# A change to a kernel

A Trainium2 kernel in raw Bass. Each change is traced through the code before it is run; then its result is given, and at the end why.

## The inputs

From the reference program:

~~~python
kernel_name = 'mk_xattn_seq_d1_seqx_r4_ef9d15'
~~~

The reference program's inputs, by name, type and shape:

~~~text
x: float32 [4, 512, 512]
ctx_2048: float32 [4, 64, 512]
L0_xattn_ln1_scale: float32 [512]
L0_xattn_ln1_offset: float32 [512]
L0_xattn_wq1: float32 [512, 2048]
L0_xattn_bq1: float32 [2048]
L0_xattn_wk1: float32 [512, 2048]
L0_xattn_bk1: float32 [2048]
L0_xattn_wv1: float32 [512, 2048]
L0_xattn_bv1: float32 [2048]
L0_xattn_wo1: float32 [2048, 512]
L0_xattn_bo1: float32 [512]
L0_xattn_bias_k1: float32 [1, 1, 16, 128]
L0_xattn_bias_v1: float32 [1, 1, 16, 128]
L0_xattn_ln2_scale: float32 [512]
L0_xattn_ln2_offset: float32 [512]
L0_xattn_wq2: float32 [512, 2048]
L0_xattn_bq2: float32 [2048]
L0_xattn_wk2: float32 [512, 2048]
L0_xattn_bk2: float32 [2048]
L0_xattn_wv2: float32 [512, 2048]
L0_xattn_bv2: float32 [2048]
L0_xattn_wo2: float32 [2048, 512]
L0_xattn_bo2: float32 [512]
L0_xattn_bias_k2: float32 [1, 1, 16, 128]
L0_xattn_bias_v2: float32 [1, 1, 16, 128]
L0_xattn_ln_mlp_scale: float32 [512]
L0_xattn_ln_mlp_offset: float32 [512]
L0_xattn_w_fc1: float32 [512, 2048]
L0_xattn_b_fc1: float32 [2048]
L0_xattn_w_fc2: float32 [2048, 512]
L0_xattn_b_fc2: float32 [512]
~~~

## The kernel

This version passes the check below. Parts that the changes do not touch are left out, as marked.

~~~python
import concourse.bass as bass
from concourse import mybir
from contextlib import ExitStack
F32 = mybir.dt.float32
F16 = mybir.dt.float16
U32 = mybir.dt.uint32
ALU = mybir.AluOpType
ACT = mybir.ActivationFunctionType
AX = mybir.AxisListType
RMAX = bass.bass_isa.ReduceOp.max
P = 128
B, Q, S, D, H, K, F = 4, 512, 64, 512, 16, 128, 2048
LAYERS = 2
C = D // P
TPB = Q // P
T = B * TPB
HS = H * S
BS = B * S
J = H // 2
G = 2
GH = H // G
FC = F // P
BLK = 512
EPS = 1e-5
QK_SCALE = float(K) ** -0.5
TOP = 2.0 ** 14
XTOP = 2.0 ** 11
LN_MAX = 23.0
EXP_MASK = 0x7F800000
WPARTS = 4
WB = FC // WPARTS
MLP_AHEAD = 3
# ... lines 33 to 38 stand in the diff
V_MLP_O = V_MLP_S + C
V_BFC1 = V_MLP_O + C
V_ALL = V_BFC1 + FC
R_BO, R_BFC2, R_LNO, R_MLP_S, R_MLP_O = 0, LAYERS, LAYERS + 1, 2 * LAYERS + 1, 2 * LAYERS + 2
WK, WQ, WV, WO = range(4)
def program(nc, x_d, ctx_d, w_d, vec_d, rows_d, w12_d, y_d):
    with ExitStack() as ctx:
        def sb(name, shape, dt=F32):
            return ctx.enter_context(nc.sbuf_tensor(name, shape, dt))
        def sem(name):
            return ctx.enter_context(nc.semaphore(name))
        mreg = sb("mreg", [P, H, 1024])
        vreg = sb("vreg", [P, B, J, BLK])
        x = sb("x", [P, T, D])
        qk_bias = sb("qk_bias", [P, B, HS])
        ls = sb("ls", [P, 2, HS])
# ... lines 55 to 57 left out
        hT = sb("hT", [P, 2, 2 * C, P], F16)
        xh = sb("xh", [P, D])
        xs = sb("xs", [P, 2, D], F16)
        crow = sb("crow", [P, D])
# ... lines 62 to 64 left out
        ones = sb("ones", [P, 1])
# ... lines 66 to 79 left out
        mw = sb("mw", [P, FC])
        lm = sb("lm", [P, 24])
        gm = sb("gm", [P, 24])
        msc = sb("msc", [P, G, C])
        up = sb("up", [P, 8])
        dn = sb("dn", [P, 8])
        dn_l = sb("dn_l", [P, G])
# ... lines 87 to 89 left out
        UP_M, UP_VW, UP_H, UP_W1, UP_W2, UP_G = 0, 2, 3, 4, 5, 6
        def gm_layer(l):
            return 8 + 8 * l
        m16 = mreg[:].rearrange("p h n -> p (h n)").bitcast(F16).rearrange(
            "p (h b c a s) -> p h b c a s", h=H, b=B, c=C, a=2)
        mblk = mreg[:].rearrange("p h (u n) -> p (h u) n", u=2)
        mblk16 = mreg[:].rearrange("p h n -> p (h n)").bitcast(F16).rearrange("p (k a n) -> p k a n", a=2, n=BLK)
        v16 = vreg[:].rearrange("p b j n -> p (b j n)").bitcast(F16).rearrange(
            "p (b j a n) -> p b j a n", b=B, j=J, a=2)
        vblk = vreg[:].rearrange("p b j n -> p (b j) n")
        vblk16 = vreg[:].rearrange("p b j n -> p (b j n)").bitcast(F16).rearrange("p (k a n) -> p k a n", a=2, n=BLK)
        cT = ls[:, 0].rearrange("p (c s) -> p c s", c=C)
        look = ls[:, 1].rearrange("p (s n) -> p s n", s=2)
        ctemp = ph[:].rearrange("p a n -> p (a n)").bitcast(F32).rearrange("p (s n) -> p s n", s=2)
        orow = qk_bias[:, 0, GH * S:]
# ... lines 105 to 108 left out
        def xh_m(m):
            return vblk[:, 6] if m < TPB else xh[:]
        def xs_m(m):
            return vblk16[:, 7] if m < TPB else xs[:]
        def k_at(h):
            return mreg[:, h, BLK:BLK + BS]
        def wk_at(h):
            return mreg[:, h, 0:BLK]
# ... lines 117 to 120 left out
        def v_at(h):
            return vreg[:, 1, h // 2, (h % 2) * BS:(h % 2 + 1) * BS]
        def mlp_rows_at(b):
            flat = vblk16[:, 0:4] if b == 0 else mblk16[:, W2_AT + FC + 4 * (b - 1):W2_AT + FC + 4 * b]
            return flat.rearrange("p k a n -> p (k a n)").rearrange("p (q e t) -> p q e t", q=TPB, e=2 * C)
        pairs = [ctx.enter_context(nc.psum_tensor(f"pair{s}", [P, 2 * BLK], F32)) for s in range(2)]
        kvp = [ctx.enter_context(nc.psum_tensor(f"kvp{s}", [P, BLK], F32)) for s in range(2)]
        acc = [ctx.enter_context(nc.psum_tensor(f"acc{s}", [P, BLK], F32)) for s in range(2)]
        vw_bank = [kvp[0][:], kvp[1][:], acc[0][:], acc[1][:], pairs[0][:, 0:BLK], pairs[0][:, BLK:2 * BLK]]
# ... lines 130 to 136 stand in the diff
        s_x = [sem(f"s_x{b}") for b in range(B)]
        s_wk = [sem(f"s_wk{j}") for j in range(J)]
        s_wq = [sem(f"s_wq{j}") for j in range(J)]
        s_wv = [sem(f"s_wv{j}") for j in range(J)]
        s_wo = [sem(f"s_wo{j}") for j in range(J)]
        s_w1 = [sem(f"s_w1_{k}") for k in range(WPARTS)]
        s_w2 = [sem(f"s_w2_{k}") for k in range(WPARTS)]
        s_look = [sem(f"s_look{k}") for k in range(2)]
        s_hT = [sem(f"s_hT{k}") for k in range(2)]
# ... lines 146 to 156 left out
        s_kv = sem("s_kv")
# ... lines 158 to 161 left out
        s_qkb = sem("s_qkb")
# ... lines 163 to 165 left out
        s_mlo = sem("s_mlo")
        s_ctemp = sem("s_ctemp")
        s_csum = sem("s_csum")
        s_crowmm = sem("s_crowmm")
        s_crow = sem("s_crow")
        s_vwsc = sem("s_vwsc")
        s_vwmm = sem("s_vwmm")
        s_vhi = sem("s_vhi")
        s_vlo = sem("s_vlo")
# ... lines 175 to 191 left out
        s_L = sem("s_L")
        s_ls = sem("s_ls")
# ... lines 194 to 201 left out
        s_phi = sem("s_phi")
        s_plo = sem("s_plo")
# ... lines 204 to 217 left out
        def pair_no(l, phase, j):
            return 2 * J * l + J * phase + j
        ATT = T * LAYERS
        def turned(eng, n):
            eng.wait_ge(s_hT[n % 2], 16 * (n // 2 + 1))
        def turned_m(eng, m):
            eng.wait_ge(s_hm[m // TPB], 16 * (m % TPB + 1))
        def w1_no(f):
            return f if f < MLP_AHEAD else 2 * f - MLP_AHEAD + 1
        def w2_no(f):
            return MLP_AHEAD + 2 * f if f <= FC - MLP_AHEAD else FC + f
        w_order = sorted([(w1_no(f), 0, f) for f in range(FC)] + [(w2_no(f), 1, f) for f in range(FC)])
# ... lines 230 to 234 left out
        def late_blocks(f):
            return range(2 * (f + MLP_AHEAD), min(2 * (f + MLP_AHEAD + 1), 2 * FC))
        @block.sync
        def _(sp):
            x_v = x_d.rearrange("(i p) d -> p i d", p=P)
            y_v = y_d.rearrange("(i p) d -> p i d", p=P)
            def w_src(l, kind, j):
                return w_d[l, kind, 2 * j:2 * j + 2].rearrange("h p n -> p h n")
            def load_wk(l, j):
                sp.dma_start(mreg[:, 2 * j:2 * j + 2, 0:BLK], w_src(l, WK, j)).then_inc(s_wk[j], 16)
            def load_wq(l, j):
                sp.dma_start(vreg[:, 0:2, j, :], w_src(l, WQ, j)).then_inc(s_wq[j], 16)
            def load_wv(l, j):
                sp.wait_ge(s_mlo, 2 * (H * l + 2 * j + 2))
                sp.dma_start(vreg[:, 0:2, j, :], w_src(l, WV, j)).then_inc(s_wv[j], 16)
            def load_wo(l, j):
                sp.dma_start(vreg[:, 2:4, j, :], w_src(l, WO, j)).then_inc(s_wo[j], 16)
            def load_x(b):
                sp.dma_start(x[:, b * TPB:(b + 1) * TPB, :], x_v[:, b * TPB:(b + 1) * TPB, :]).then_inc(s_x[b], 16)
            def load_orow(l):
                sp.dma_start(orow, rows_d[R_LNO + l:R_LNO + l + 1, :].to_broadcast([P, D])).then_inc(s_orow, 16)
            def load_look(l, n):
                if FC * l + n >= 2:
                    sp.wait_ge(s_lookmag, FC * l + n - 1)
                at = (l * FC + n) * BLK
                sp.dma_start(look[:, n % 2], w12_d[:, at:at + BLK]).then_inc(s_look[n % 2], 16)
            def turn_rows(n):
                sp.wait_ge(s_xlo, n + 1)
                if n >= 2:
                    sp.wait_ge(s_L, 2 * (n - 1))
                sp.dma_start_transpose(hT[:, n % 2], xs[:].rearrange("p a d -> p (a d)")).then_inc(s_hT[n % 2], 16)
            def turn_mlp(m):
                sp.wait_ge(s_mxlo, m + 1)
                b, q = divmod(m, TPB)
                sp.dma_start_transpose(mlp_rows_at(b)[:, q], xs_m(m).rearrange("p a d -> p (a d)")).then_inc(s_hm[b], 16)
            def turn_hi(n):
                sp.wait_ge(s_phi, n + 1)
                if n >= 2:
                    sp.wait_ge(s_pv, n - 1)
                sp.dma_start_transpose(pt_hi[:, n % 2], ph[:, 0]).then_inc(s_pthi[n % 2], 16)
            def turn_lo(n):
                sp.wait_ge(s_plo, n + 1)
# ... lines 277 to 285 stand in the diff
            for j in range(2, J):
                load_wk(0, j)
                load_wq(0, j - 1)
            load_wq(0, J - 1)
            sp.wait_ge(s_acc0, 1)
            sp.dma_start(crow[0:1, :], rows_d[R_BO:R_BO + 1, :]).then_inc(s_row, 16)
            load_x(0)
            for j in range(J):
                load_wo(0, j)
            for l in range(LAYERS):
# ... lines 296 to 301 left out
                for n in range(J + 2, FC):
# ... lines 303 to 310 left out
                last = l == LAYERS - 1
                for i in range(1, T):
# ... lines 313 to 316 left out
                    if not last and i == T - 1:
                        sp.dma_start(cT, ctx_d.rearrange("p (c s) -> p c s", c=C)).then_inc(s_ctx, 16)
                    if i + 2 < T:
                        turn_rows(base + i + 2)
                    if last:
                        if i == 6:
                            sp.wait_ge(s_pv, base + TPB)
                            sp.dma_start(srow_m, rows_d[R_MLP_S:R_MLP_S + 1, :].to_broadcast([P, D])).then_inc(s_mrow, 16)
                            sp.dma_start(orow_m, rows_d[R_MLP_O:R_MLP_O + 1, :].to_broadcast([P, D])).then_inc(s_mrow, 16)
                        if i >= 8 and i % 2 == 0:
                            turn_mlp((i - 8) // 2)
                        for n in range(WPARTS):
                            if i == 10 + n + n // 2:
                                sp.wait_ge(s_pv, base + 2 * TPB + TPB * (n // 2))
                                at = W1_AT + n * WB
                                sp.dma_start(vblk[:, at:at + WB, :].rearrange("p k n -> p (k n)"),
                                             w12_d[:, n * WB * BLK:(n + 1) * WB * BLK]).then_inc(s_w1[n], 16)
                        if i == 15:
                            sp.wait_ge(s_xc, ATT)
                            sp.dma_start(crow[:], rows_d[R_BFC2:R_BFC2 + 1, :].to_broadcast([P, D])).then_inc(s_row, 16)
                    else:
                        if i == 8:
                            sp.wait_ge(s_L, 2 * (base + 2 * TPB))
                            sp.wait_ge(s_ls, 2 * (base + 2 * TPB))
# ... lines 341 to 343 left out
                        if i >= 9:
                            sp.wait_ge(s_pv, base + 2 * TPB)
                            load_wq(l + 1, i - 9)
                if not last:
# ... lines 348 to 351 left out
                    sp.dma_start(crow[0:1, :], rows_d[R_BO + l + 1:R_BO + l + 2, :]).then_inc(s_row, 16)
# ... lines 353 to 355 left out
                else:
                    sp.wait_ge(s_L, 2 * (base + T))
                    for n in range(WPARTS):
# ... lines 359 to 362 left out
                        src = w12_d[:, FC * BLK + n * WB * BLK:FC * BLK + (n + 1) * WB * BLK]
                        sp.dma_start(mblk[:, at:at + WB, :].rearrange("p k n -> p (k n)"), src).then_inc(s_w2[n], 16)
            for b in range(B):
                if b + 1 < B:
                    for q in range(TPB):
                        turn_mlp(TPB * (b + 1) + q)
                for q in range(TPB):
                    i = TPB * b + q
# ... lines 371 to 374 left out
        def _(pool):
            g = nc.gpsimd
            g.memset(neg_half[:], -0.5)
            g.memset(ones[:], 1.0).then_inc(s_const, 1)
# ... lines 379 to 390 left out
            def rstd_mlp(m):
                pool.wait_ge(s_mmv, m + 1)
                g.tensor_scalar(ve_m[:], mv_m[:, 1:2], EPS, XTOP ** -2, ALU.add, ALU.mult).then_inc(s_mve, 1)
                pool.wait_ge(s_mve, m + 1)
                g.tensor_tensor(rstd_m[:], ve_m[:], neg_half[:], ALU.pow).then_inc(s_mrstd, 1)
# ... lines 396 to 404 left out
            def add_crow(n):
                pool.wait_ge(s_xh, n + 1)
                pool.wait_ge(s_crow, n // T + 1)
                g.tensor_tensor(x[:, n % T, :], x[:, n % T, :], crow[:], ALU.add).then_inc(s_xc, 1)
            def add_crow_mlp(m):
                pool.wait_ge(s_mxh, m + 1)
                pool.wait_ge(s_row, 16 * (LAYERS + 1))
                g.tensor_tensor(x[:, m, :], x[:, m, :], crow[:], ALU.add).then_inc(s_mxc, 1)
            def normalise(n):
                pool.wait_ge(s_rc, n + 1)
                v = ls[:, n % 2].rearrange("p (h s) -> p h s", h=H)
                g.tensor_tensor(v, v, tot[:, n % 2, :].unsqueeze(2).to_broadcast([P, H, S]), ALU.mult).then_inc(s_prob, 1)
            def crow_part(l, h):
                pool.wait_ge(s_wo[h // 2], 16 * (l + 1))
# ... lines 419 to 421 left out
                if h:
                    pool.wait_ge(s_csum, H * l + h)
                else:
                    pool.wait_ge(s_row, 16 * (l + 1))
                g.tensor_tensor(crow[:], crow[:], ctemp[:, h % 2], ALU.add).then_inc(s_csum, 1)
            for l in range(LAYERS):
# ... lines 428 to 430 left out
                g.memset(crow[:], 0.0).then_inc(s_acc0, 1)
# ... lines 432 to 455 left out
                for i in range(2, T):
# ... lines 457 to 465 left out
                        lo_mlp(q - 1)
                    normalise(base + i)
                    if late and q < TPB:
                        if i % 2 == 0:
                            rstd_mlp(q)
                        else:
                            affine_mlp(q)
# ... lines 473 to 492 stand in the diff
                    if b + 1 < B and f >= 12:
                        add_crow_mlp(TPB * (b + 1) + f - 12)
        @block.scalar
        def _(act):
            a = nc.scalar
            def kv_evict(l, phase, j):
                u = pair_no(l, phase, j)
                act.wait_ge(s_kvmm, u + 1)
                for hh in range(2):
                    h = 2 * j + hh
                    dst = v_at(h) if phase else k_at(h)
                    last = a.activation(dst, kvp[j % 2][:, hh * BS:(hh + 1) * BS], ACT.Identity,
                                        bias=kvb[:, l, phase, h:h + 1])
                last.then_inc(s_kv, 1)
            def m_head(l, h):
                n = H * l + h
                act.wait_ge(s_qkbmm, n + 1)
                if h == GH:
                    act.wait_ge(s_bq, H * (l + 1))
                a.activation(qk_bias[:, :, h * S:(h + 1) * S], acc[h % 2][:, 0:BS].rearrange("p (b s) -> p b s", b=B),
                             ACT.Copy, scale=QK_SCALE).then_inc(s_qkb, 1)
                act.wait_ge(s_mmm, n + 1)
                act.wait_ge(s_msc, G * l + h // GH + 1)
                for c in range(C):
                    last = a.activation(m16[:, h, :, c, 0, :],
                                        pairs[h % 2][:, c * BS:(c + 1) * BS].rearrange("p (b s) -> p b s", b=B),
                                        ACT.Copy, scale=msc[:, h // GH, c:c + 1])
                    if c % 2:
                        last.then_inc(s_mhi, 1)
            def rows_hi(n):
                act.wait_ge(s_xh, n + 1)
                if n:
                    turned(act, n - 1)
                a.activation(xs[:, 0], xh[:], ACT.Copy).then_inc(s_xhi, 1)
            def hi_mlp(m):
                act.wait_ge(s_mxa, m + 1)
                if m == TPB:
                    turned(act, ATT - 1)
                if m:
                    turned_m(act, m - 1)
                a.activation(xs_m(m)[:, 0], xh_m(m), ACT.Copy).then_inc(s_mxhi, 1)
            def w_hi(k):
                landed, src, dst, col = w_block(k)
                act.wait_ge(landed, 16)
                if k == 0:
                    act.wait_ge(s_mxlo, TPB)
                    turned_m(act, TPB - 1)
                _, second, f = w_order[k]
# ... lines 541 to 551 stand in the diff
                act.wait_ge(s_ntop, n + 1)
                a.activation(etop[:, slot], ntop[:, slot], ACT.Exp).then_inc(s_etop, 1)
                for h in range(H):
                    at = slice(h * S, (h + 1) * S)
                    last = a.activation(ls[:, slot, at], ls[:, slot, at], ACT.Exp, bias=ntop[:, slot, h:h + 1])
                last.then_inc(s_exp, 1)
            def probs_hi(n):
                act.wait_ge(s_prob, n + 1)
# ... lines 560 to 568 stand in the diff
                if l == 0:
                    act.wait_ge(s_kvb, 1)
                for j in range(J):
                    kv_evict(l, 0, j)
                for h in range(H):
                    m_head(l, h)
                for j in range(J):
                    kv_evict(l, 1, j)
                    if j == 3:
# ... lines 578 to 598 stand in the diff
                    probs_hi(base + i - 1)
                    exps(base + i)
                    if i + 2 < T:
                        rows_hi(base + i + 2)
                    if l == LAYERS - 1:
                        if i >= 8 and i % 2 == 0:
                            hi_mlp((i - 8) // 2)
                        if i == 15:
                            for k in range(MLP_AHEAD):
                                w_hi(k)
                probs_hi(base + T - 1)
# ... lines 610 to 617 stand in the diff
                    o = V_BFC1 + f
                    a.activation(g32[:, f % 2], kvp[f % 2][:], ACT.Gelu, scale=dn_f[:, 0:1],
                                 bias=vec[:, o:o + 1]).then_inc(s_gelu, 1)
                    if n == 0:
                        w_hi(MLP_AHEAD)
                    if n == 1:
                        w_hi(MLP_AHEAD + 1)
# ... lines 625 to 631 left out
        def _(dve):
# ... lines 633 to 639 left out
            def power(src, at, n=1):
# ... lines 641 to 643 left out
                link(v.reciprocal(up[:, at:at + n], p_ap))
                link(v.tensor_scalar(up[:, at:at + n], up[:, at:at + n], TOP, None, ALU.mult))
# ... lines 646 to 649 left out
            def k_mag(l, j):
                dve.wait_ge(s_kv, pair_no(l, 0, j) + 1)
                magnitude(mx[:, 0, 2 * j:2 * j + 2], mreg[:, 2 * j:2 * j + 2, BLK:BLK + BS])
# ... lines 653 to 655 left out
            def offset_bias(l, h):
# ... lines 657 to 660 left out
                v.tensor_tensor_reduce(qk_bias[:, 1 + h % (B - 1), GH * S:], wqv_at(h), orow, 1.0, vec[:, o:o + 1], ALU.mult, ALU.add,
                                       bq[:, h:h + 1]).then_inc(s_bq, 1)
            def m_max(l, grp):
                dve.wait_ge(s_mag, mags[0])
                at = gm_layer(l) + 2 * grp
                v.tensor_reduce(lm[:, at:at + 2], mx[:, :, grp * GH:(grp + 1) * GH], AX.X, ALU.max).then_inc(s_lm, 1)
            def m_scale(l, grp):
                at = gm_layer(l) + 2 * grp
                dve.wait_ge(s_gm, 2 + 3 * l + grp)
                link(v.tensor_scalar(bound[:, 0:1], gm[:, at:at + 1], gm[:, at + 1:at + 2], bound[:, 1 + l:2 + l],
                                     ALU.mult, ALU.mult))
                power(bound[:, 0:1], UP_M + grp)
                o = l * V_LAYER + V_LNS
                v.tensor_scalar(msc[:, grp], vec[:, o:o + C], up[:, UP_M + grp:UP_M + grp + 1], None,
                                ALU.mult).then_inc(s_msc, 1)
                dve.wait_ge(s_msc, G * l + grp + 1)
                link(v.tensor_scalar(dn_l[:, grp:grp + 1], dn[:, UP_M + grp:UP_M + grp + 1], QK_SCALE / XTOP, None,
                                     ALU.mult))
            def m_lo_chunk(l, h, c):
                dve.wait_ge(s_mhi, 2 * (H * l + h) + c // 2 + 1)
                last = v.scalar_tensor_tensor(m16[:, h, :, c, 1, :],
                                              pairs[h % 2][:, c * BS:(c + 1) * BS].rearrange("p (b s) -> p b s", b=B),
                                              msc[:, h // GH, c:c + 1], m16[:, h, :, c, 0, :],
                                              ALU.mult, ALU.subtract)
                if c % 2:
                    last.then_inc(s_mlo, 1)
            def m_lo(l, h):
                for c in range(C):
# ... lines 689 to 694 left out
            def m_lo_and_scale(l, h, grp):
                at = gm_layer(l) + 2 * grp
                o = l * V_LAYER + V_LNS
                dn_g, up_g = dn[:, UP_M + grp:UP_M + grp + 1], up[:, UP_M + grp:UP_M + grp + 1]
                m_lo_chunk(l, h, 0)
                dve.wait_ge(s_gm, 2 + 3 * l + grp)
# ... lines 701 to 716 left out
                v.tensor_scalar(msc[:, grp], vec[:, o:o + C], up_g, None, ALU.mult).then_inc(s_msc, 1)
# ... lines 718 to 720 left out
                mark(v.tensor_scalar(dn_l[:, grp:grp + 1], dn_g, QK_SCALE / XTOP, None, ALU.mult))
                m_lo_chunk(l, h + 1, 3)
                marked()
                dve.wait_ge(s_msc, G * l + grp + 1)
            def look_mag(l, n):
                dve.wait_ge(s_look[n % 2], 16 * (FC // 2 * l + n // 2 + 1))
                v.tensor_reduce(mw[:, n:n + 1], look[:, n % 2], AX.X, ALU.max,
                                apply_absolute_value=True).then_inc(s_lookmag, 1)
            def row_stats(n):
                if n < T:
                    dve.wait_ge(s_x[n // TPB], 16)
                else:
                    dve.wait_ge(s_xr, n - T + 1)
                v.bn_stats(stats[:], x[:, n % T, :]).then_inc(s_bn, 1)
                dve.wait_ge(s_bn, n + 1)
                v.bn_aggr(mv[:], stats[:]).then_inc(s_mv, 1)
# ... lines 737 to 745 left out
                dve.wait_ge(s_mbn, m + 1)
                v.bn_aggr(mv_m[:], stats_m[:]).then_inc(s_mmv, 1)
            def norm_mlp(m):
                dve.wait_ge(s_mrstd, m + 1)
                if m == TPB:
                    dve.wait_ge(s_xlo, ATT)
                if m:
# ... lines 753 to 763 stand in the diff
                tile_logits(n, 1)
                tile_maxima(n)
            def tile_logits(n, grp):
                slot = n % 2
                b = n % T // TPB
# ... lines 769 to 774 stand in the diff
                slot = n % 2
                dve.wait_ge(s_ls, 2 * n + 2)
                v.tensor_reduce(top[:, slot], ls[:, slot].rearrange("p (h s) -> p h s", h=H), AX.X,
                                ALU.max).then_inc(s_top, 1)
                dve.wait_ge(s_top, n + 1)
                v.tensor_scalar(ntop[:, slot], top[:, slot], -1.0, 0.0, ALU.mult, ALU.min).then_inc(s_ntop, 1)
            def tile_sums(n):
                slot = n % 2
                dve.wait_ge(s_exp, n + 1)
                v.tensor_reduce(tot[:, slot], ls[:, slot].rearrange("p (h s) -> p h s", h=H), AX.X,
                                ALU.add).then_inc(s_sum, 1)
                dve.wait_ge(s_sum, n + 1)
                dve.wait_ge(s_etop, n + 1)
                v.tensor_tensor(tot[:, slot], tot[:, slot], etop[:, slot], ALU.add).then_inc(s_tot, 1)
                dve.wait_ge(s_tot, n + 1)
                v.reciprocal(tot[:, slot], tot[:, slot]).then_inc(s_rc, 1)
            def probs_lo(n):
                dve.wait_ge(s_phi, n + 1)
                if n:
                    dve.wait_ge(s_ptlo, 16 * n)
                v.scalar_tensor_tensor(ph[:, 1], ls[:, n % 2], TOP, ph[:, 0], ALU.mult,
                                       ALU.subtract).then_inc(s_plo, 1)
            def tile_out(n):
                dve.wait_ge(s_pv, n + 1)
                dve.wait_ge(s_xc, n + 1)
                v.scalar_tensor_tensor(x[:, n % T, :], acc[n % 2][:], dn_vw[:, 0:1], x[:, n % T, :],
                                       ALU.mult, ALU.add).then_inc(s_xr, 1)
            def w_lo(k):
                landed, src, dst, col = w_block(k)
                dve.wait_ge(s_whi, k + 1)
                v.scalar_tensor_tensor(dst[:, 1], src, up[:, col:col + 1], dst[:, 0], ALU.mult,
                                       ALU.subtract).then_inc(s_wlo, 1)
            dve.wait_ge(s_vec, 16)
            for l in range(LAYERS):
                o = l * V_LAYER
                last = v.tensor_tensor(kvb[:, l], vec[:, o + V_BK:o + V_BK + 2 * H].rearrange("p (a h) -> p a h", a=2),
                                       vec[:, o + V_BIASK:o + V_BIASK + 2 * H].rearrange("p (a h) -> p a h", a=2),
                                       ALU.subtract)
            last.then_inc(s_kvb, 1)
            for k, (o, n) in enumerate(((V_LNS, C), (V_LAYER + V_LNS, C), (V_MLP_S, C), (V_MLP_O, C), (V_BFC1, FC))):
                last = v.tensor_reduce(lm[:, k:k + 1], vec[:, o:o + n], AX.X, ALU.max, apply_absolute_value=True)
            last.then_inc(s_lm, 1)
# ... lines 817 to 820 left out
            for l in range(LAYERS):
                base = T * l
                last_layer = l == LAYERS - 1
                for j in range(J):
                    if l and j == 1:
                        probs_lo(base - 1)
# ... lines 827 to 837 left out
                        m_scale(l, 0)
                m_max(l, 1)
                for h in range(H):
                    if h < 2:
                        m_lo(l, h)
                        offset_bias(l, H - 2 + h)
                    elif h == GH - 2:
# ... lines 845 to 852 stand in the diff
                    if j == 3:
                        norm_rows(base)
                        row_stats(base + 1)
                    if j == 5:
                        norm_rows(base + 1)
# ... lines 858 to 866 stand in the diff
                dve.wait_ge(s_lookmag, FC * (l + 1))
                at = gm_layer(l) + 4
# ... lines 869 to 902 stand in the diff
                    if i + 3 < T:
                        row_stats(base + i + 3)
                    tile_out(base + i - 2)
                    if last_layer and i == 7:
                        dve.wait_ge(s_mrow, 32)
                        link(v.tensor_scalar(srow_m, srow_m, up[:, UP_H:UP_H + 1], 1.0 / XTOP, ALU.mult, ALU.mult))
                        v.tensor_scalar(orow_m, orow_m, up[:, UP_H:UP_H + 1], None,
                                        ALU.mult).then_inc(s_mlpsc, 1)
                    if late and q < TPB:
# ... lines 912 to 915 left out
                    tile_sums(base + i)
# ... lines 917 to 931 left out
            probs_lo(ATT - 1)
            tile_out(ATT - 2)
            w_lo(MLP_AHEAD)
            def g_lo(n):
                slot = n % 2
                dve.wait_ge(s_ghi, n + 1)
                v.scalar_tensor_tensor(gh[:, slot, 1], g32[:, slot], up[:, UP_G:UP_G + 1], gh[:, slot, 0],
                                       ALU.mult, ALU.subtract).then_inc(s_g, 1)
            def batch_out(b):
                for q in range(TPB):
                    i = TPB * b + q
                    if q < TPB - 1:
                        dve.wait_ge(s_fc2t, (TPB - 1) * b + q + 1)
                    else:
                        dve.wait_ge(s_fc2, FC * (b + 1))
                    dve.wait_ge(s_mxc, i + 1)
                    v.scalar_tensor_tensor(x[:, i, :], pairs[q // 2][:, (q % 2) * BLK:(q % 2 + 1) * BLK], dn_f[:, 1:2],
                                           x[:, i, :], ALU.mult, ALU.add).then_inc(s_y, 1)
# ... lines 950 to 957 stand in the diff
                        tile_out(ATT - 1)
                        w_lo(MLP_AHEAD + 1)
                        w_lo(MLP_AHEAD + 2)
# ... lines 961 to 972 stand in the diff
        def _(pe):
            t_ = nc.tensor
            def kv_pair(l, phase, j):
                u = pair_no(l, phase, j)
                if u:
                    pe.wait_ge((s_wv if phase else s_wk)[j], 16 * (l + 1) - (16 if phase == 0 and j == 0 else 0))
                if u >= 2:
                    pe.wait_ge(s_kv, u - 1)
# ... lines 981 to 991 stand in the diff
            def m_head(l, h):
                n = H * l + h
                pe.wait_ge(s_bq, n + 1)
                pe.wait_ge(s_kv, pair_no(l, 0, h // 2) + 1)
                if h >= 2:
                    pe.wait_ge(s_qkb, n - 1)
                elif l:
                    pe.wait_ge(s_xr, T * l)
                t_.matmul(acc[h % 2][:, 0:BS], bq[:, h:h + 1].to_broadcast([P, P]), k_at(h),
                          start=True, stop=True).then_inc(s_qkbmm, 1)
                pe.wait_ge(s_wq[h // 2], 16 * (l + 1))
                if h < 2 and l:
                    pe.wait_ge(s_ls, 2 * T * l)
                for c in range(C):
                    if h >= 2:
                        pe.wait_ge(s_mlo, 2 * (n - 2) + c // 2 + 1)
# ... lines 1008 to 1018 stand in the diff
                        pe.wait_ge(s_kv, pair_no(l, 1, J))
                    elif k < 4:
                        pe.wait_ge(s_qkb, H * (l + 1))
                    else:
                        pe.wait_ge(s_ls, 2 * (T * l + 1))
                    for par in range(2):
                        last = t_.matmul(vw_bank[k % VW_BANKS][par * S:(par + 1) * S, :],
                                         v_at(2 * j + par)[:, b * S:(b + 1) * S], wo_at(2 * j + par),
# ... lines 1027 to 1049 stand in the diff
                slot = n % 2
                pe.wait_ge(s_pthi[slot], 16 * (n // 2 + 1))
                if i == 0:
                    pe.wait_ge(s_vlo, B * J * (l + 1))
                elif i == 1:
                    pe.wait_ge(s_crow, l + 1)
                if n >= 2:
                    pe.wait_ge(s_xr, n - 1)
                for half, vhalves in ((0, (0, 1)), (1, (0,))):
                    if half:
                        pe.wait_ge(s_ptlo, 16 * (n + 1))
                    for j in range(J):
                        for vhalf in vhalves:
                            last = t_.matmul(acc[slot][:], pt_lo[:, j, :] if half else pt_hi[:, slot, j, :],
                                             v16[:, b, j, vhalf], start=(j == 0 and half + vhalf == 0),
                                             stop=(j == J - 1 and half == 1))
                last.then_inc(s_pv, 1)
            def fc1(b, f):
                n = FC * b + f
# ... lines 1069 to 1071 left out
                pe.wait_ge(s_hm[b], 16 * TPB)
                rows = mlp_rows_at(b)
                w = vblk16[:, W1_OUT + f]
                for c in range(C):
                    for whalf, half in ((0, 0), (0, 1), (1, 0)):
                        last = t_.matmul(kvp[f % 2][:], w[:, whalf, c * P:(c + 1) * P], rows[:, :, half * C + c, :],
                                         start=(c == 0 and whalf + half == 0), stop=(c == C - 1 and whalf == 1))
                last.then_inc(s_fc1, 1)
            def fc2(b, f):
                n = FC * b + f
                pe.wait_ge(s_g, n + 1)
                pe.wait_ge(s_wlo, w2_no(f) + 1)
                if n == 0:
                    pe.wait_ge(s_ls, 2 * ATT)
                w = mblk16[:, W2_OUT + f]
                for q in range(TPB):
                    if f == 0 and b:
                        pe.wait_ge(s_y, TPB * (b - 1) + q + 1)
                    for half, whalf in ((0, 0), (0, 1), (1, 0)):
                        last = t_.matmul(pairs[q // 2][:, (q % 2) * BLK:(q % 2 + 1) * BLK],
                                         gh[:, f % 2, half, q * P:(q + 1) * P], w[:, whalf],
                                         start=(f == 0 and half + whalf == 0), stop=(f == FC - 1 and half == 1))
                    if f == FC - 1 and q < TPB - 1:
                        last.then_inc(s_fc2t, 1)
                last.then_inc(s_fc2, 1)
            pe.wait_ge(s_const, 1)
            for l in range(LAYERS):
                base = T * l
                if l:
                    pe.wait_ge(s_ctx, 16 * l)
                for j in range(J):
                    if l and j == 2:
                        attend(base - 1)
                    kv_pair(l, 0, j)
                for h in range(H):
                    m_head(l, h)
# ... lines 1108 to 1124 stand in the diff
            fc1(0, 1)
            attend(ATT - 1)
            fc2(0, 0)
            for n in range(1, B * FC):
                if n + 1 < B * FC:
                    fc1((n + 1) // FC, (n + 1) % FC)
                fc2(n // FC, n % FC)
def kernel(**inputs):
# ... lines 1133 to 1138 left out
    def heads_in(m):
        return m.reshape(C, P, H, K).transpose(2, 1, 0, 3).reshape(H, P, C * K)
# ... lines 1141 to 1148 left out
    arrays = {
        "x": w["x"].reshape(B * Q, D),
        "ctxT": w["ctx_2048"].reshape(BS, C, P).transpose(2, 1, 0).reshape(P, C * BS),
# ... lines 1152 to 1155 left out
        "w12": np.concatenate([w["w_fc1"].reshape(C, P, FC, P).transpose(1, 2, 0, 3).reshape(P, FC * D),
                               w["w_fc2"].reshape(FC, P, D).transpose(1, 0, 2).reshape(P, FC * D)], axis=1),
# ... lines 1158 to 1165 left out
~~~

## The check

Each version is built for the chip and then run in the instruction-level simulator with its race detector on. The run must end, and the outputs must be finite and agree with the reference within bounds. A version can fail by a data race, a semaphore race, a deadlock, NaN or inf, wrong values, a read of memory that it has not written, or a refusal by the build. The simulator fills memory that was never written with NaN and refuses most reads of bytes that still belong to an earlier tile. The race detector takes semaphore waits and drains, with what follows from them, as order. Queue order serves between TensorE's matmuls and transposes, except in the row-tile case below; on another engine it does not order a compute instruction's write after an earlier compute instruction's read, whatever the distance. It also counts as data races, when nothing orders them, two engines on one PSUM bank and 32-partition quadrant, reads included; two matmuls from different row tiles of one tiling mode into one bank and quadrant; and two Pool instructions in which different Q7 cores both read or both write the same 16 partitions, the cores being counted from each operand's start partition. A wait on an engine's compute instruction covers its earlier compute instructions. Most reads of SBUF or PSUM bytes last written under another tensor's name are refused, padding included.

## Change 1, to the kernel above

~~~diff
--- before.py
+++ after.py
@@ -33,6 +33,7 @@
 W1_AT, W1_OUT = 8, 6
 W2_AT, W2_OUT = 2, 0
 VW_BANKS = 6
+M_LOOKS = 5
 V_BQ, V_BK, V_BV, V_BIASK, V_BIASV, V_LNS = 0, H, 2 * H, 3 * H, 4 * H, 5 * H
 V_LAYER = 5 * H + C
 V_MLP_S = LAYERS * V_LAYER
@@ -130,7 +131,7 @@
         s_vec = sem("s_vec")
         s_ctx = sem("s_ctx")
         s_ctx0 = [sem(f"s_ctx0_{c}") for c in range(C)]
-        s_wk0 = [sem(f"s_wk0_{h}") for h in range(2)]
+        s_wk0 = sem("s_wk0_1")
         s_orow = sem("s_orow")
         s_row = sem("s_row")
         s_mrow = sem("s_mrow")
@@ -277,9 +278,9 @@
                 if n >= 1:
                     sp.wait_ge(s_pv, n)
                 sp.dma_start_transpose(pt_lo[:], ph[:, 1]).then_inc(s_ptlo, 16)
-            for c in range(C // 2):
+            for c in range(C):
                 sp.dma_start(cT[:, c, :], ctx_d[:, c * BS:(c + 1) * BS]).then_inc(s_ctx0[c], 16)
-            sp.dma_start(mreg[:, 1, 0:BLK], w_d[0, WK, 1]).then_inc(s_wk0[1], 16)
+            sp.dma_start(mreg[:, 1, 0:BLK], w_d[0, WK, 1]).then_inc(s_wk0, 16)
             load_wk(0, 1)
             load_orow(0)
             load_wq(0, 0)
@@ -473,20 +474,19 @@
             for b in range(B):
                 for f in range(FC):
                     n = FC * b + f
-                    m = TPB * (b + 1) + f // 3
-                    more = b + 1 < B and f < 12
-                    if more and f % 3 == 2:
+                    e = f - 1 if b == 0 else f
+                    m = TPB * (b + 1) + e // 3
+                    more = b + 1 < B and 0 <= e < 12
+                    if more and e % 3 == 2:
                         lo_mlp(m)
                     pool.wait_ge(s_gelu, n + 1)
                     if n >= 2:
                         pool.wait_ge(s_fc2, n - 1)
                     g.tensor_scalar(gh[:, f % 2, 0], g32[:, f % 2], up[:, UP_G:UP_G + 1], 1.0,
                                     ALU.mult, ALU.mult).then_inc(s_ghi, 1)
-                    if more and f % 3 == 0 and n:
+                    if more and e % 3 == 0:
                         rstd_mlp(m)
-                    if more and f % 3 == 1:
-                        if n == 1:
-                            rstd_mlp(m)
+                    if more and e % 3 == 1:
                         affine_mlp(m)
                     if b == 0 and 8 <= f < 12:
                         add_crow_mlp(f - 8)
@@ -541,11 +541,11 @@
                 if f >= 2:
                     act.wait_ge(s_wlo, (w2_no if second else w1_no)(f - 2) + 1)
                 a.activation(dst[:, 0], src, ACT.Copy, scale=up[:, col:col + 1]).then_inc(s_whi, 1)
-            def vw_hi(l, j):
-                for b in range(B):
-                    k = B * (J * l + j) + b
-                    act.wait_ge(s_vwmm, k + 1 if b == 0 else B * (J * l + j + 1))
-                    a.activation(v16[:, b, j, 0], vw_bank[(B * j + b) % VW_BANKS], ACT.Copy,
+            def vw_hi(l, first, end):
+                for k in range(first, end):
+                    j, b = divmod(k, B)
+                    act.wait_ge(s_vwmm, B * (J * l + j) + (1 if b == 0 else B))
+                    a.activation(v16[:, b, j, 0], vw_bank[k % VW_BANKS], ACT.Copy,
                                  scale=up[:, UP_VW:UP_VW + 1]).then_inc(s_vhi, 1)
             def exps(n):
                 slot = n % 2
@@ -560,9 +560,8 @@
                 if n:
                     act.wait_ge(s_pthi[(n - 1) % 2], 16 * ((n - 1) // 2 + 1))
                 a.activation(ph[:, 0], ls[:, n % 2], ACT.Copy, scale=TOP).then_inc(s_phi, 1)
-            act.dma_start(mreg[:, 0, 0:BLK], w_d[0, WK, 0]).then_inc(s_wk0[0], 16)
-            for c in range(C // 2, C):
-                act.dma_start(cT[:, c, :], ctx_d[:, c * BS:(c + 1) * BS]).then_inc(s_ctx0[c], 16)
+            for c in range(C):
+                act.dma_start(mreg[:, 0, c * P:(c + 1) * P], w_d[0, WK, 0][:, c * P:(c + 1) * P]).then_inc(s_ctx0[c], 16)
             act.dma_start(vec[:], vec_d).then_inc(s_vec, 16)
             for l in range(LAYERS):
                 base = T * l
@@ -578,21 +577,18 @@
                         rows_hi(base)
                     if j == 5:
                         rows_hi(base + 1)
-                rows_hi(base + 2)
                 act.wait_ge(s_vwsc, l + 1)
                 act.wait_ge(s_csum, H * (l + 1))
-                vw_hi(l, 0)
+                vw_hi(l, 0, 3)
+                rows_hi(base + 2)
+                vw_hi(l, 3, 8)
                 exps(base)
-                vw_hi(l, 1)
+                vw_hi(l, 8, 17)
                 probs_hi(base)
-                vw_hi(l, 2)
-                vw_hi(l, 3)
-                vw_hi(l, 4)
+                vw_hi(l, 17, 21)
+                rows_hi(base + 3)
+                vw_hi(l, 21, B * J)
                 exps(base + 1)
-                vw_hi(l, 5)
-                rows_hi(base + 3)
-                vw_hi(l, 6)
-                vw_hi(l, 7)
                 act.wait_ge(s_crowmm, l + 1)
                 a.activation(crow[:], acc[1][:], ACT.Copy).then_inc(s_crow, 1)
                 for i in range(2, T):
@@ -610,8 +606,9 @@
             for b in range(B):
                 for f in range(FC):
                     n = FC * b + f
-                    if b + 1 < B and f < 12 and f % 3 == 2:
-                        hi_mlp(TPB * (b + 1) + f // 3)
+                    e = f - 1 if b == 0 else f
+                    if b + 1 < B and 0 <= e < 12 and e % 3 == 2:
+                        hi_mlp(TPB * (b + 1) + e // 3)
                     act.wait_ge(s_fc1, n + 1)
                     if n >= 2:
                         act.wait_ge(s_g, n - 1)
@@ -753,11 +750,11 @@
                     dve.wait_ge(s_mxlo, m)
                 v.tensor_scalar(xh_m(m), x[:, m, :], mv_m[:, 0:1], rstd_m[:, 0:1], ALU.subtract,
                                 ALU.mult).then_inc(s_mxh, 1)
-            def vw_lo(l, j):
-                for b in range(B):
-                    k = B * (J * l + j) + b
-                    dve.wait_ge(s_vhi, k + 1)
-                    v.scalar_tensor_tensor(v16[:, b, j, 1], vw_bank[(B * j + b) % VW_BANKS], up[:, UP_VW:UP_VW + 1],
+            def vw_lo(l, first, end):
+                for k in range(first, end):
+                    j, b = divmod(k, B)
+                    dve.wait_ge(s_vhi, B * J * l + k + 1)
+                    v.scalar_tensor_tensor(v16[:, b, j, 1], vw_bank[k % VW_BANKS], up[:, UP_VW:UP_VW + 1],
                                            v16[:, b, j, 0], ALU.mult, ALU.subtract).then_inc(s_vlo, 1)
             def tile_top(n):
                 tile_logits(n, 0)
@@ -769,6 +766,8 @@
                 at = slice(grp * BLK, (grp + 1) * BLK)
                 dve.wait_ge(s_L, 2 * n + grp + 1)
                 dve.wait_ge(s_qkb, H * (n // T + 1))
+                if n % T == 2:
+                    dve.wait_ge(s_plo, n - 1)
                 v.scalar_tensor_tensor(ls[:, slot, at], pairs[slot][:, at], dn_l[:, grp:grp + 1],
                                        qk_bias[:, b, at], ALU.mult, ALU.add).then_inc(s_ls, 1)
             def tile_maxima(n):
@@ -845,8 +844,10 @@
                         m_lo_and_scale(l, h, 1)
                     elif h != GH - 1:
                         m_lo(l, h)
-                    if h % 2:
-                        look_mag(l, h // 2)
+                    if h == 3:
+                        look_mag(l, 0)
+                    if h % 2 and h > GH:
+                        look_mag(l, (h - GH) // 2 + 1)
                 for j in range(J):
                     if j == 1:
                         row_stats(base)
@@ -858,9 +859,8 @@
                         row_stats(base + 2)
                     dve.wait_ge(s_wo[j], 16 * (l + 1))
                     magnitude(mx[:, 1, 2 * j:2 * j + 2], vreg[:, 2:4, j, :])
-                    if j < J // 2:
-                        look_mag(l, J + 2 * j)
-                        look_mag(l, J + 2 * j + 1)
+                    for n in range(M_LOOKS + 2 * j, min(M_LOOKS + 2 * j + 2, FC)):
+                        look_mag(l, n)
                     dve.wait_ge(s_kv, pair_no(l, 1, j) + 1)
                     magnitude(mx[:, 0, j:j + 1], vreg[:, 1, j, :])
                 dve.wait_ge(s_mag, mags[0])
@@ -869,34 +869,41 @@
                 v.tensor_reduce(lm[:, at:at + 1], mx[:, 0, 0:J], AX.X, ALU.max)
                 v.tensor_reduce(lm[:, at + 1:at + 2], mx[:, 1], AX.X, ALU.max)
                 v.tensor_reduce(lm[:, at + 2:at + 3], mw[:], AX.X, ALU.max).then_inc(s_lm, 1)
+                tile_logits(base, 0)
                 norm_rows(base + 2)
-                row_stats(base + 3)
-                tile_logits(base, 0)
                 dve.wait_ge(s_gm, 4 + 3 * l)
                 link(v.tensor_scalar(bound[:, 0:1], gm[:, at:at + 1], gm[:, at + 1:at + 2], float(K), ALU.mult, ALU.mult))
                 power(bound[:, 0:1], UP_VW)
                 v.tensor_scalar(dn_vw[:], dn[:, UP_VW:UP_VW + 1], 1.0 / TOP, None, ALU.mult).then_inc(s_vwsc, 1)
                 dve.wait_ge(s_vwsc, l + 1)
                 tile_logits(base, 1)
+                row_stats(base + 3)
+                vw_lo(l, 0, 5)
                 tile_maxima(base)
-                vw_lo(l, 0)
-                vw_lo(l, 1)
-                tile_sums(base)
-                vw_lo(l, 2)
-                vw_lo(l, 3)
-                probs_lo(base)
-                tile_top(base + 1)
-                vw_lo(l, 4)
+                vw_lo(l, 5, 7)
                 norm_rows(base + 3)
                 row_stats(base + 4)
-                vw_lo(l, 5)
-                tile_sums(base + 1)
-                vw_lo(l, 6)
-                vw_lo(l, 7)
+                vw_lo(l, 7, 8)
+                tile_sums(base)
+                vw_lo(l, 8, 16)
+                tile_logits(base + 1, 0)
+                vw_lo(l, 16, 21)
+                tile_logits(base + 1, 1)
+                vw_lo(l, 21, 29)
+                tile_maxima(base + 1)
+                vw_lo(l, 29, 30)
+                probs_lo(base)
+                vw_lo(l, 30, B * J)
                 for i in range(2, T):
                     late = last_layer and i >= 6
                     q = (i - 6) // 2
-                    tile_top(base + i)
+                    if i == 2:
+                        tile_logits(base + 2, 0)
+                        tile_logits(base + 2, 1)
+                        tile_sums(base + 1)
+                        tile_maxima(base + 2)
+                    else:
+                        tile_top(base + i)
                     probs_lo(base + i - 1)
                     if i + 2 < T:
                         norm_rows(base + i + 2)
@@ -950,8 +957,9 @@
             for b in range(B):
                 for f in range(FC):
                     n = FC * b + f
-                    m = TPB * (b + 1) + f // 3
-                    more = b + 1 < B and f < 12
+                    e = f - 1 if b == 0 else f
+                    m = TPB * (b + 1) + e // 3
+                    more = b + 1 < B and 0 <= e < 12
                     if n != 1:
                         g_lo(n)
                     if n == 0:
@@ -961,12 +969,12 @@
                         g_lo(1)
                     if b and f == 0:
                         batch_out(b - 1)
-                    if more and f % 3 == 0:
+                    if more and e % 3 == 0:
                         stats_mlp(m)
                     if b == 0:
                         for k in late_blocks(f):
                             w_lo(k)
-                    if more and f % 3 == 0:
+                    if more and e % 3 == 0:
                         norm_mlp(m)
             batch_out(B - 1)
         @block.tensor
@@ -981,11 +989,11 @@
                 for hh in range(2):
                     h = 2 * j + hh
                     w = wqv_at(h) if phase else wk_at(h)
-                    if u == 0:
-                        pe.wait_ge(s_wk0[hh], 16)
+                    if u == 0 and hh:
+                        pe.wait_ge(s_wk0, 16)
                     for c in range(C):
                         if u == 0 and hh == 0:
-                            pe.wait_ge(s_ctx0[c], 16)
+                            pe.wait_ge(s_ctx0[c], 32)
                         last = t_.matmul(kvp[j % 2][:, hh * BS:(hh + 1) * BS], w[:, c * P:(c + 1) * P], cT[:, c, :],
                                          start=(c == 0), stop=(c == C - 1))
                 last.then_inc(s_kvmm, 1)
@@ -1008,11 +1016,12 @@
                     last = t_.matmul(pairs[h % 2][:, c * BS:(c + 1) * BS], wqv_at(h)[:, c * P:(c + 1) * P], k_at(h),
                                      start=True, stop=True)
                 last.then_inc(s_mmm, 1)
-            def vw_pair(l, j):
-                pe.wait_ge(s_wo[j], 16 * (l + 1))
-                pe.wait_ge(s_kv, pair_no(l, 1, j) + 1)
-                for b in range(B):
-                    k = B * j + b
+            def vw(l, first, end):
+                for k in range(first, end):
+                    j, b = divmod(k, B)
+                    if b == 0:
+                        pe.wait_ge(s_wo[j], 16 * (l + 1))
+                        pe.wait_ge(s_kv, pair_no(l, 1, j) + 1)
                     if k >= VW_BANKS:
                         pe.wait_ge(s_vlo, B * J * l + k - VW_BANKS + 1)
                     elif k < 2:
@@ -1027,23 +1036,26 @@
                                          start=True, stop=True)
                     last.then_inc(s_vwmm, 1)
             def logits(n):
+                for grp in range(G):
+                    logits_of(n, grp)
+            def logits_of(n, grp):
                 l, i = divmod(n, T)
                 b = i // TPB
                 slot = n % 2
-                pe.wait_ge(s_hT[slot], 16 * (n // 2 + 1))
-                if i == 0:
-                    pe.wait_ge(s_mlo, 2 * H * (l + 1))
-                elif i == 2:
-                    pe.wait_ge(s_vlo, B * J * l + 30)
+                if grp == 0:
+                    pe.wait_ge(s_hT[slot], 16 * (n // 2 + 1))
+                    if i == 0:
+                        pe.wait_ge(s_mlo, 2 * H * (l + 1))
+                if i == 2:
+                    pe.wait_ge(s_vlo, B * J * l + 29 + grp)
                 if i >= 2:
-                    pe.wait_ge(s_ls, 2 * (n - 1))
-                for grp in range(G):
-                    for c in range(C):
-                        for half, mhalf in ((0, 0), (0, 1), (1, 0)):
-                            last = t_.matmul(pairs[slot][:, grp * BLK:(grp + 1) * BLK], hT[:, slot, half * C + c, :],
-                                             m16[:, grp * GH:(grp + 1) * GH, b, c, mhalf, :],
-                                             start=(c == 0 and half + mhalf == 0), stop=(c == C - 1 and half == 1))
-                    last.then_inc(s_L, 1)
+                    pe.wait_ge(s_ls, 2 * (n - 2) + grp + 1)
+                for c in range(C):
+                    for half, mhalf in ((0, 0), (0, 1), (1, 0)):
+                        last = t_.matmul(pairs[slot][:, grp * BLK:(grp + 1) * BLK], hT[:, slot, half * C + c, :],
+                                         m16[:, grp * GH:(grp + 1) * GH, b, c, mhalf, :],
+                                         start=(c == 0 and half + mhalf == 0), stop=(c == C - 1 and half == 1))
+                last.then_inc(s_L, 1)
             def attend(n):
                 l, i = divmod(n, T)
                 b = i // TPB
@@ -1108,17 +1120,16 @@
                 for j in range(J):
                     kv_pair(l, 1, j)
                 logits(base)
-                for j in range(J):
-                    if j == J // 2:
-                        logits(base + 1)
-                    vw_pair(l, j)
+                vw(l, 0, 8)
+                logits_of(base + 1, 0)
+                vw(l, 8, 13)
+                logits_of(base + 1, 1)
+                vw(l, 13, B * J)
+                pe.wait_ge(s_csum, H * (l + 1))
+                pe.wait_ge(s_vlo, B * J * l + 28)
+                t_.matmul(acc[1][:], ones[:, 0:1].to_broadcast([P, P]), crow[:], start=True, stop=True).then_inc(s_crowmm, 1)
                 for i in range(2, T):
                     logits(base + i)
-                    if i == 2:
-                        pe.wait_ge(s_csum, H * (l + 1))
-                        pe.wait_ge(s_vlo, B * J * l + 28)
-                        t_.matmul(acc[1][:], ones[:, 0:1].to_broadcast([P, P]), crow[:],
-                                  start=True, stop=True).then_inc(s_crowmm, 1)
                     attend(base + i - 2)
                 attend(base + T - 2)
             fc1(0, 0)
~~~

### Trace

1. Hunks, in the diff's order.
   - `M_LOOKS = 5` is added.
   - `s_wk0` becomes one semaphore. SP loads all four cT chunks, and ACT loads head 0's WK in four column pieces that also increment `s_ctx0[c]`.
   - Pool, ACT and DVE: the MLP row work for b = 0 shifts by one (`e = f - 1`).
   - `vw_hi` and `vw_lo` take block ranges, and the layer middle is reordered on ACT and DVE. `rows_hi(base + 2)` moves behind `s_vwsc`.
   - `tile_logits` gains a wait on `s_plo` (ls slot 0).
   - `look_mag` is redistributed.
   - PE: `s_ctx0` waits for 32, `vw` takes ranges, `logits_of` works per half of a pair, and the crow matmul moves earlier.

2. Are the start-up loads fully waited for? `s_ctx0[c]` gets 16 from SP's cT chunk and 16 from ACT's `mreg[:, 0, c*P:(c+1)*P]`. PE waits `s_ctx0[c], 32` before matmul c of head 0, which reads just those two pieces. The Trainium skill warns that two DMAs on one semaphore make an intermediate count ambiguous; 32 is the full total, so both have landed. Head 1 waits `s_wk0` at 16, and cT was already waited for on PE. The pieces are [128, 128] on both sides, issued from a queue that may issue DMAs. `u == 0` skips `s_wk[0]`, and in layer 1 the 16*(l+1)-16 form is untouched.

3. Are all 16 look blocks taken once, in order? h == 3 gives 0. h = 9, 11, 13, 15 give (h-8)//2+1 = 1, 2, 3, 4. The j loop gives 5,6; 7,8; 9,10; 11,12; 13,14; and 15 at j = 5. That is 16 in order, so `s_look[n % 2]` counts fit.
   Can SP stall on the later magnitudes? `load_look(n)` waits magnitude n-1. SP's interleaving with `load_wv` is left out. If look j+2 follows wv j, look 7 needs magnitude 6, which is block 5. DVE takes block 5 at j = 0 before it waits on any phase-1 `s_kv`, so that order does not cycle. A `turn_rows(base + 1)` ahead of a look could not have worked earlier, when looks ended at j = 3 and `norm_rows(base + 1)` came at j = 5.

4. PSUM banks of `vw`. Block k uses bank k % 6, and PE waits `s_vlo` at k-5 for k >= 6.
   - Block 6 waits 1, block 31 waits 26: the last reader of the bank each time.
   - Blocks 4 and 5 (pairs[0]) wait `s_ls` 2(Tl+1), both halves of tile base read.
   - The last users are k = 26 (acc[0]), 27 (acc[1]), 28 and 29 (pairs[0] halves). The crow matmul on acc[1] waits 28.
   - `logits_of(base + 2, grp)` waits `29 + grp`, covering 28 for half 0 and 29 for half 1.
   - `attend(base)` waits all 32.
   - `vw(l, 13, ...)` starts at j = 3, b = 1; its wo and kv waits ran at k = 12.

5. Per-half logits waits. `s_ls >= 2(n-2)+grp+1` is exactly the read of half grp of tile n-2, and DVE increments `s_ls` in tile and half order throughout. `logits_of(base + 1, 1)` has no hT wait, but group 0 on the same queue made it. `turn_rows(n)` waits `s_L` 2(n-1), both halves of n-2, before reusing hT.

6. Does the ACT/DVE/PE ring deadlock?
   - ACT k = 0..2 needs vwmm 4; matmuls 0..3 need no `s_vlo`.
   - `rows_hi(base + 2)` needs `norm_rows(base + 2)`, which DVE runs before its `s_gm` wait, and an older transpose.
   - ACT 3..4 then lets DVE's `vw_lo(l, 0, 5)` finish. k = 5 waits vwmm 8, whose matmul 7 needs vlo 2.
   - `tile_maxima(base)`, `vw_lo(5, 7)`, then `norm_rows(base + 3)`. It needs Pool's rstd of base+3 and the end of the lower half of base+2, both fed already.
   - `exps(base)` follows k = 7, and `tile_sums(base)` follows `vw_lo(7, 8)`.
   - k = 9 needs matmul 11, thus vlo 6; k = 13 needs matmul 15, vlo 10; k = 16 needs vlo 11. DVE's `vw_lo(5, 7)` supplies the 6 and its 8..15 the 10 and 11, since ACT stays ahead.
   - `probs_hi(base)` needs the normalise, fed by `tile_sums(base)`.
   - k = 17 needs matmul 19, vlo 14; k = 21 needs matmul 23, vlo 18; k = 29 needs matmul 31, vlo 26. All are earlier on DVE.
   - `probs_lo(base)` comes after, and `probs_hi(base)` is long past. `exps(base + 1)` follows k = 31 on ACT and `tile_maxima(base + 1)` on DVE.
   No cycle shows in the printed lines. Pool's order of gm, rstd and normalise there is left out, so it stays a residual risk: Pool must reduce gm before the lower half of base+2, and must do rstd of base+3 before normalise(base).

7. ls slot 0 reuse. `probs_lo(base)` reads ls[0]; after two `vw_lo` blocks `tile_logits(base + 2, 0)` writes it. DVE program order is not enough for a write after a read. The new wait is `s_plo, n - 1` = base+1, exactly `probs_lo(base)`; for l = 1, n = 18, it is 17. Slot 0's ACT reader `probs_hi(base)` is covered through `s_phi`.
   For i >= 3, `tile_sums(n-1)` self-waits lie between `probs_lo(n-2)` and `tile_logits(n)`, so those are ordered.

8. ph reuse. `probs_hi(base + 1)` overwrites ph[:, 0], which `probs_lo(base)` reads. It waits `s_prob` from normalise(base+1), fed by `tile_sums(base + 1)`, now after `tile_logits(base + 2, ...)` and thus after the `s_plo` wait. ctemp aliases ph, and ACT waits full `s_csum` beforehand. tot, top and ntop are slotted by parity, so maxima of base+2 and sums of base+1 do not meet.

9. vreg overwrites. `vw_hi` at b > 0 destroys V or WO of pair j, and waits all four products of that pair. b = 0 covers only the spent WV slot and waits one. The crow parts' WO reads are covered by `s_csum`, and DVE's magnitudes precede `s_vwsc`. These hold unchanged by range splitting.

10. The MLP shift. For b = 0: f = 1 stats, norm and rstd of row 4; f = 2 affine; f = 3 hi and lo; the last row, 7, ends at f = 12. f = 0 gives e = -1, excluded. At f = 1 Pool runs ghi(1), then rstd(4). DVE does stats_mlp(4) before the norm that waits for it, so there is no loop. norm_mlp(5) at f = 4 waits `s_mxlo` 5, given at f = 3. `add_crow_mlp(4)` at f = 12 and (7) at f = 15 follow norms at f = 1 and 10. fc1(1, 0), issued ahead at n = 15, needs s_hm[1], ready after f = 12. For b >= 1, e = f gives the old order.

11. Weighing: no printed line yields a fault. The riskiest new access is the write of ls[0] by `tile_logits(base + 2, 0)`, closed by `dve.wait_ge(s_plo, n - 1)`. The remaining doubt is a deadlock through Pool's unseen order around `s_gm` and the base+3 rows. The forecast is a pass.

Verdict before the run: it passes the check (chance of passing: 80 in 100).

### Result

The version passed the check. It also gave the right result on a Trainium2 chip.

## Why change 1 passed

A near version failed with a data race:

~~~text
RaceCondition: Single-core race (core 0)
WRITE(ls) without proper synchronization with prior op READ(ls) which is DVE instruction #242, but this WRITE is only synchronized with DVE instructions through #239.
Prior Instruction I-3632 : DVE TensorScalarPtr wait:S[s_phi]>=1 out=[dt.float16@ph_set+1024:[[2048, 128], [1, 1024]]] in=[dt.float32@ls_set:[[2048, 128], [1, 1024]], 16384, dt.float16@ph_set:[[2048, 128], [1, 1024]]] op0=AluOpType.mult reverse0=False op1=AluOpType.subtract reverse1=False apply_transpose=False is_tensor_scalar_addr=False is_scalar_tensor_tensor=True is_tensor_tensor_scan=False negate_second_output=False  update:S[s_plo]++1
[cut]
~~~

From that version to this one:

~~~diff
--- before.py
+++ after.py
@@ -767,4 +767,6 @@
                 dve.wait_ge(s_L, 2 * n + grp + 1)
                 dve.wait_ge(s_qkb, H * (n // T + 1))
+                if n % T == 2:
+                    dve.wait_ge(s_plo, n - 1)
                 v.scalar_tensor_tensor(ls[:, slot, at], pairs[slot][:, at], dn_l[:, grp:grp + 1],
                                        qk_bias[:, b, at], ALU.mult, ALU.add).then_inc(s_ls, 1)
~~~

The likeliest break is the reuse of `ls` slot 0. `probs_lo(base)` reads it, and `tile_logits(base + 2, 0)` overwrites it with only `vw_lo(l, 30, B * J)` between them on DVE. The check's rule is that queue order outside TensorE does not order a compute instruction's write after an earlier compute instruction's read.

Before the change, `tile_top(base + 1)` stood after `probs_lo(base)`, and its wait on `s_ls` covered the read. PE's `s_vlo` wait for 30 also reached a block issued after that read. The reorder removed both: `tile_maxima(base + 1)` and blocks 28 and 29 now come before `probs_lo(base)`. The new PE wait `29 + grp` therefore passes no order over the read.

The near version lacks only the two lines in `tile_logits`. Its message names a READ of `ls` by DVE #242, waiting `s_phi` >= 1 and incrementing `s_plo`: `probs_lo(0)`. The write is ordered only through #239. The message does not print the writer; it is likely `tile_logits(2, 0)`.

Here `if n % T == 2: dve.wait_ge(s_plo, n - 1)` waits for 1 in layer 0 and 17 in layer 1, exactly the increments of `probs_lo(0)` and `probs_lo(16)`. Group 1 waits too.

The trace in hindsight. The forecast was right. Step 7 decided it: it found the read and write of slot 0, refused DVE program order as protection, and recounted the `s_plo` value. Two steps leaned on left-out lines and said so: step 3 assumed where SP puts `load_wv` among the look loads, and step 6 left Pool's order around `s_gm` and the base+3 rows open. The pass settles both for deadlock in the simulator, and the run on a chip gave the right result. Step 7 did not name which former waits the reorder had removed.

To carry over. When instructions are reordered on DVE, list for each buffer slot the last read before its next write, and check that some semaphore wait between them still covers that read. Here part of the order had come from waits in `tile_maxima` and from PE's `s_vlo` count, and both moved ahead of the read.
